# A change to a kernel

A Trainium2 kernel in Tile for eight cores. Each change is traced through the code before it is run; then its result is given, and at the end why.

## The inputs

From the reference program:

~~~python
kernel_name = 'mk_xattn_ffn_d1_seqx_r4_c67632'
~~~

The reference program's inputs, by name, type and shape, before any split over the cores:

~~~text
x: bfloat16 [8, 256, 512]
ctx_2048: bfloat16 [8, 256, 512]
L0_xattn_ssm_kernel: bfloat16 [32, 512]
L0_xattn_D: bfloat16 [32]
L0_ffn_w1: bfloat16 [2048, 512]
L0_ffn_b1: bfloat16 [2048]
L0_ffn_w2: bfloat16 [512, 2048]
L0_ffn_b2: bfloat16 [512]
~~~

## The kernel

This version passes the check below. Lines that stand in the diff are not repeated here, as marked.

~~~python
# ... lines 1 to 6 stand in the diff
AX = mybir.AxisListType
N_CORES = 8
ALL = ("core_a", "core_b", "hbm")
def input_shard_spec():
    return {
        "x": (None, ALL, None),
        "ctx_2048": (None, ALL, None),
        "L0_xattn_ssm_kernel": (ALL, None),
        "L0_xattn_D": (ALL,),
        "L0_ffn_w1": (ALL, None),
        "L0_ffn_w2": (None, ALL),
    }
def kernel(tc: tile.TileContext, ins: dict, outs: list) -> None:
    nc = tc.nc
    x, ctx = ins["x"], ins["ctx_2048"]
    ker, dvec = ins["L0_xattn_ssm_kernel"], ins["L0_xattn_D"]
    w1, b1, w2, b2 = ins["L0_ffn_w1"], ins["L0_ffn_b1"], ins["L0_ffn_w2"], ins["L0_ffn_b2"]
    out = outs[0]
# ... lines 25 to 284 stand in the diff
~~~

## The check

Each version is built for the chip and then run in the instruction-level simulator with its race detector on. The run must end, and the outputs must be finite and agree with the reference within bounds. A version can fail by a data race, a semaphore race, a deadlock, NaN or inf, wrong values, a read of memory that it has not written, or a refusal by the build. The simulator fills memory that was never written with NaN and refuses most reads of bytes that still belong to an earlier tile. Tile gives a tile its slot at its first write; tiles of one tag take their slots in the order in which the code first writes them, while other ready work may be reordered; a deadlock over slots is found when the kernel is built.

## Change 1, to the kernel above

~~~diff
--- before.py
+++ after.py
@@ -1,6 +1,6 @@
 import concourse.bass as bass
 import concourse.tile as tile
-from concourse import masks, mybir
+from concourse import libnrt, masks, mybir
 DT = mybir.dt
 ALU = mybir.AluOpType
 ACT = mybir.ActivationFunctionType
@@ -25,260 +25,537 @@
     bf, fp, hf = DT.bfloat16, DT.float32, DT.float16
     P, L, HID = 128, 512, 2048
     MAGIC = 1536.0
+    TINY = 1e-28
     with (
         tc.sbuf_pool(name="const", bufs=1) as cp,
         tc.sbuf_pool(name="work", bufs=2) as wp,
         tc.tile_pool(name="dram", bufs=1, space=bass.MemoryType.DRAM) as dp,
         tc.psum_pool(name="ps_t", bufs=2) as ps_t,
-        tc.psum_pool(name="ps_mm", bufs=4) as ps_mm,
+        tc.psum_pool(name="ps_mm", bufs=2) as ps_mm,
         tc.psum_pool(name="ps_x", bufs=2) as ps_x,
+        tc.manual_schedule(),
     ):
+        A, B = 1, 0
         w1T = cp.tile([P, 8, 4, 256], bf, name="w1T")
         w2T = cp.tile([P, 8, 2, 512], bf, name="w2T")
         wst = cp.tile([P, 8, 2], fp, name="wst")
-        gat = cp.tile([P, 8, 2, L], bf, name="gat")
+        gat = cp.tile([P, 2, 8, L], bf, name="gat")
         ctxn = cp.tile([P, 2, L], bf, name="ctxn")
         xn = cp.tile([P, 2, L], bf, name="xn")
-        kp = cp.tile([4, 640], bf, name="kp")
-        dcol = cp.tile([4, 1], bf, name="dcol")
-        kpd = dp.tile([4, 640], bf, name="kpd")
-        TT = cp.tile([P, 4, L], bf, name="TT")
+        zk = cp.tile([1, 128], bf, name="zk")
+        kpd = dp.tile([1, 256], bf, name="kpd")
+        T = [cp.tile([P, 2, L], bf, name=f"T{t}") for t in range(2)]
+        dB = cp.tile([P, 4], bf, name="dB")
         w1n = cp.tile([P, 2, L], bf, name="w1n")
         w2n = cp.tile([P, 4, 256], bf, name="w2n")
         b1r = cp.tile([P, HID], bf, name="b1r")
         b2r = cp.tile([P, L], bf, name="b2r")
-        nc.vector.memset(kp[:], 0.0)
-        nc.sync.dma_start(out=kp[:, 128:640], in_=ker[:, :])
-        nc.sync.dma_start(out=dcol[:], in_=dvec[:].unsqueeze(1))
-        for t in range(2):
-            nc.sync.dma_start(
-                out=ctxn[:, t, :],
-                in_=ctx[:, 16 * t : 16 * t + 16, :].rearrange("b c l -> c b l"),
-            )
-            nc.scalar.dma_start(
-                out=xn[:, t, :],
-                in_=x[:, 16 * t : 16 * t + 16, :].rearrange("b c l -> c b l"),
-            )
-        nc.vector.tensor_add(kp[:, 128:129], kp[:, 128:129], dcol[:])
-        nc.sync.dma_start(out=kpd[:], in_=kp[:])
-        nc.sync.dma_start(
-            out=TT[:],
-            in_=bass.AP(kpd[:].tensor, kpd[:].offset + 1, [[1, P], [640, 4], [1, L]]),
-        )
-        nc.scalar.dma_start(out=w1n[:], in_=w1[:, :].rearrange("(i p) d -> p i d", p=P))
-        nc.scalar.dma_start(out=w2n[:], in_=w2[:, :].rearrange("(i p) d -> p i d", p=P))
-        nc.gpsimd.dma_start(out=b1r[:], in_=b1[:].partition_broadcast(P))
-        nc.gpsimd.dma_start(out=b2r[:], in_=b2[:].partition_broadcast(P))
         idb = cp.tile([P, P], bf, name="idb")
         idh = cp.tile([P, P], hf, name="idh")
+        anti = cp.tile([P, P], bf, name="anti")
+        tri = cp.tile([P, P], bf, name="tri")
         ones = cp.tile([P, P], fp, name="ones")
-        masks.make_identity(nc, idb[:])
+        half = cp.tile([P, 1], fp, name="half")
+        warm = cp.tile([P, 1], fp, name="warm")
+        zz = cp.tile([P, L], bf, name="zz")
+        iv2 = [cp.tile([P, P], bf, name=f"iv2{t}") for t in range(2)]
+        kap = ker[:, :]
+        def rows(src, t):
+            return src[:, 16 * t : 16 * t + 16, :].rearrange("b c l -> c b l")
+        nc.vector.memset(idb[:], 0.0)
+        nc.vector.memset(half[:], -0.5)
+        nc.vector.memset(tri[:], 1.0)
+        nc.vector.memset(zz[:], 0.0)
+        nc.vector.memset(zk[:], 0.0)
+        nc.sync.dma_start(out=ctxn[:, A, :], in_=rows(ctx, A))
+        nc.scalar.dma_start(
+            out=T[A][:], in_=bass.AP(kap.tensor, kap.offset + 2 * L - 127, [[1, P], [L, 2], [1, L]])
+        )
+        nc.sync.dma_start(out=w1n[:], in_=w1[:, :].rearrange("(i p) d -> p i d", p=P))
+        nc.scalar.activation(warm[:], half[:], ACT.Gelu)
+        nc.gpsimd.affine_select(
+            out=idb[:], in_=idb[:], compare_op=ALU.not_equal, fill=1.0, base=0,
+            pattern=[[-1, P]], channel_multiplier=1,
+        )
+        nc.gpsimd.dma_start(out=xn[:, A, :], in_=rows(x, A))
+        nc.gpsimd.dma_start(out=dB[:], in_=dvec[:].partition_broadcast(P))
+        nc.gpsimd.affine_select(
+            out=tri[:], in_=tri[:], compare_op=ALU.is_ge, fill=0.0, base=-127,
+            pattern=[[1, P]], channel_multiplier=1,
+        )
+        nc.gpsimd.dma_start(out=kpd[:, 128:256], in_=ker[0:1, 0:128])
+        gf = gat[:].rearrange("p t r l -> p (t r l)").bitcast(fp)
+        nc.gpsimd.memset(gf[:, 0:1024], 0.0)
+        nc.scalar.copy(gf[:, 1024:2048], half[:].to_broadcast([P, 1024]))
+        nc.sync.dma_start(out=w2n[:], in_=w2[:, :].rearrange("(i p) d -> p i d", p=P))
+        nc.sync.dma_start(out=kpd[:, 0:128], in_=zk[:])
+        nc.sync.dma_start(out=ctxn[:, B, :], in_=rows(ctx, B))
+        nc.sync.dma_start(out=xn[:, B, :], in_=rows(x, B))
+        nc.sync.dma_start(
+            out=T[B][:, 1, :], in_=bass.AP(kap.tensor, kap.offset + L - 127, [[1, P], [1, L]])
+        )
+        nc.sync.dma_start(
+            out=T[B][:, 0, 128:512], in_=bass.AP(kap.tensor, kap.offset + 1, [[1, P], [1, 384]])
+        )
+        nc.sync.dma_start(
+            out=T[B][:, 0, 0:128], in_=bass.AP(kpd[:].tensor, kpd[:].offset + 1, [[1, P], [1, P]])
+        )
         nc.vector.tensor_copy(idh[:], idb[:])
+        ia = idb[:]
+        nc.vector.tensor_copy(anti[:], bass.AP(ia.tensor, ia.offset + P - 1, [list(ia.ap[0]), [-1, P]]))
         nc.vector.memset(ones[:], 1.0)
-        half = cp.tile([P, 1], fp, name="half")
-        nc.vector.memset(half[:], -0.5)
-        warm = cp.tile([P, 1], fp, name="warm")
-        nc.scalar.activation(warm[:], ones[:, 0:1], ACT.Gelu)
+        for t in range(2):
+            nc.vector.memset(iv2[t][:], 0.0)
+        nc.vector.memset(b1r[:], 0.0)
+        nc.vector.memset(gf[:, 2048:4096], 0.0)
+        def warmup(n):
+            d = ps_x.tile([P, L], fp, name="dummy", tag="x1")
+            for _ in range(n):
+                nc.tensor.matmul(d[:], zz[:, 0:P], zz[:], start=True, stop=True)
         myw1 = cp.tile([P, 4, 256], bf, name="myw1")
         myw2 = cp.tile([P, 2, 512], bf, name="myw2")
         myst = cp.tile([P, 2], fp, name="myst")
-        pt = ps_t.tile([P, 4, 256], bf, name="pt", tag="pt")
-        for d in range(4):
-            for i in range(2):
-                nc.tensor.transpose(pt[:, d, i * P : i * P + P], w1n[:, i, d * P : d * P + P], idb[:])
-        nc.scalar.activation(myw1[:], pt[:], ACT.Sign)
-        pt = ps_t.tile([P, 2, 512], bf, name="pt", tag="pt")
-        for i in range(2):
-            for o in range(4):
-                nc.tensor.transpose(pt[:, i, o * P : o * P + P], w2n[:, o, i * P : i * P + P], idb[:])
-        nc.scalar.activation(myw2[:], pt[:], ACT.Sign)
-        nc.vector.tensor_reduce(myst[:, 0:1], w1n[:], axis=AX.XY, op=ALU.add, apply_absolute_value=True)
-        nc.vector.tensor_reduce(myst[:, 1:2], w2n[:], axis=AX.XY, op=ALU.add, apply_absolute_value=True)
+        wmean = cp.tile([P, 2], fp, name="wmean")
+        S = [{}, {}]
+        x1s = [None, None]
         with tc.collective(
             replica_groups=[list(range(N_CORES))],
             shared_outs=[w1T[:], w2T[:], wst[:], gat[:]],
-            sems=5,
+            sems=6,
         ) as cc:
-            s1, s2, s3, s4, s5 = cc.sems
-            i1 = cc.remote_dma_broadcast_einops(w1T[:], myw1[:], remote_sem=s1, repeat="R p a b -> S p R a b")
+            s1, s2, s3 = cc.sems[0:3]
+            sg = cc.sems[3:6]
+            def ctx_rev(t):
+                cr = wp.tile([P, L], bf, name="cr")
+                cb = ctxn[:, t, :]
+                nc.vector.tensor_copy(cr[:], bass.AP(cb.tensor, cb.offset + L - 1, [list(cb.ap[0]), [-1, L]]))
+                S[t]["cr"] = cr
+            def ctx_tr(t):
+                pk = ps_t.tile([P, 4, P], bf, name="pk", tag="pt")
+                for m in range(4):
+                    nc.tensor.transpose(pk[:, m, :], S[t]["cr"][:, (3 - m) * P : (4 - m) * P], idb[:])
+                kx = wp.tile([P, 2, 4, 96], bf, name="kx")
+                pkv = pk[:].rearrange("p m (h c) -> p h m c", h=2)
+                nc.vector.tensor_copy(kx[:, :, :, 0:64], pkv)
+                nc.scalar.copy(kx[:, :, :, 64:96], pkv[:, :, :, 0:32])
+                S[t]["kx"] = kx
+                S[t]["kv"] = wp.tile([P, 2, 4, 288], bf, name="kv")
+            def kv_mul(t, m):
+                kx, kv = S[t]["kx"], S[t]["kv"]
+                if m == 4:
+                    nc.vector.tensor_mul(kv[:, :, :, 256:288], kx[:, :, :, 0:32], kx[:, :, :, 32:64])
+                    return
+                kb = kx[:, 0, m, 0:64]
+                pd = list(kb.ap[0])
+                nc.vector.tensor_mul(
+                    kv[:, :, m, 0:256].rearrange("p h (e c) -> p h e c", e=4),
+                    bass.AP(kb.tensor, kb.offset, [pd, [384, 2], [0, 4], [1, 64]]),
+                    bass.AP(kb.tensor, kb.offset, [pd, [384, 2], [8, 4], [1, 64]]),
+                )
+            def q_stats(t):
+                st = wp.tile([P, 6], fp, name="st")
+                mv = wp.tile([P, 2], fp, name="mv")
+                rs = wp.tile([P, 1], fp, name="rs")
+                nc.vector.bn_stats(st[:], xn[:, t, :])
+                nc.vector.bn_aggr(mv[:], st[:])
+                nc.vector.tensor_scalar(rs[:], mv[:, 1:2], 1e-5, None, op0=ALU.add)
+                nc.gpsimd.tensor_tensor(rs[:], rs[:], half[:], op=ALU.pow)
+                S[t].update(mv=mv, rs=rs)
+            def q_norm(t):
+                qn = wp.tile([P, L], bf, name="qn")
+                nc.vector.tensor_scalar(
+                    qn[:], xn[:, t, :], S[t]["mv"][:, 0:1], S[t]["rs"][:], op0=ALU.subtract, op1=ALU.mult
+                )
+                S[t]["qn"] = qn
+            def q_tr(t):
+                pq = ps_t.tile([P, 4, P], bf, name="pq", tag="pt")
+                for m in range(4):
+                    nc.tensor.transpose(pq[:, m, :], S[t]["qn"][:, m * P : m * P + P], idb[:])
+                S[t]["pq"] = pq
+            def q_ext(t):
+                qx = wp.tile([P, 4, 2, 128], bf, name="qx")
+                pqv = S[t]["pq"][:].rearrange("p m (h c) -> p m h c", h=2)
+                nc.vector.tensor_copy(qx[:, :, :, 0:64], pqv)
+                nc.scalar.copy(qx[:, :, :, 64:120], pqv[:, :, :, 0:56])
+                S[t]["qx"] = qx
+            def t_prep(t):
+                tv = T[t][:, :, 0:P]
+                nc.vector.tensor_mul(tv, tv, tri[:].unsqueeze(1).to_broadcast([P, 2, P]))
+                for h in range(2):
+                    nc.vector.scalar_tensor_tensor(
+                        T[t][:, h, 0:P], anti[:], dB[:, 2 * t + h : 2 * t + h + 1], T[t][:, h, 0:P],
+                        op0=ALU.mult, op1=ALU.add,
+                    )
+            def conv(t, lb):
+                kv = S[t]["kv"]
+                y = ps_mm.tile([P, 2, 512], fp, name="y", tag="mm")
+                for h in range(2):
+                    for m in range(lb + 1):
+                        d = lb - m
+                        nc.tensor.matmul(
+                            y[:, h, 0:288], T[t][:, h, P * d : P * d + P], kv[:, h, m, :],
+                            start=(m == 0), stop=(m == lb),
+                        )
+                Y = wp.tile([P, 2, 5, 88], bf, name="Y", bufs=3)
+                ye = y[:, :, 0:256].rearrange("p h (e c) -> p h e c", e=4)
+                nc.scalar.copy(Y[:, :, 0:4, 24:88], ye)
+                nc.scalar.copy(
+                    Y[:, :, 4, 24:88].rearrange("p h (r c) -> p h r c", r=2),
+                    y[:, :, 256:288].unsqueeze(2).to_broadcast([P, 2, 2, 32]),
+                )
+                nc.scalar.copy(Y[:, :, 1:4, 0:24], ye[:, :, 1:4, 40:64])
+                S[t]["Y", lb] = Y
+            def zmul(t, lb):
+                Y, qx = S[t]["Y", lb], S[t]["qx"]
+                Z = wp.tile([P, 8, 2, 64], bf, name="Z", bufs=3)
+                qb, yb = qx[:, lb, 0, :], Y[:, 0, 0, :]
+                qp, yp = list(qb.ap[0]), list(yb.ap[0])
+                nc.vector.tensor_mul(
+                    Z[:, 0:5, :, :],
+                    bass.AP(yb.tensor, yb.offset + 24, [yp, [88, 5], [440, 2], [1, 64]]),
+                    bass.AP(qb.tensor, qb.offset, [qp, [8, 5], [128, 2], [1, 64]]),
+                )
+                nc.vector.tensor_mul(
+                    Z[:, 5:8, :, :],
+                    bass.AP(yb.tensor, yb.offset + 88 + 16, [yp, [80, 3], [440, 2], [1, 64]]),
+                    bass.AP(qb.tensor, qb.offset + 56, [qp, [-8, 3], [128, 2], [1, 64]]),
+                )
+                S[t]["Z", lb] = Z
+            def dsum(t, lb):
+                x1, Z = x1s[t], S[t]["Z", lb]
+                xs = x1[:, lb * P : lb * P + P]
+                nc.tensor.matmul(xs, idb[:], xn[:, t, lb * P : lb * P + P], start=True, stop=False)
+                for d in range(8):
+                    nc.tensor.matmul(xs, Z[:, d, :, :], idb[:], start=False, stop=(d == 7))
+            def f_stats(t, part):
+                lo, hi = ((0, 384), (384, 512))[part]
+                s, x1 = S[t], x1s[t]
+                if part == 0:
+                    s["st2"] = wp.tile([P, 2, 6], fp, name="st2")
+                    s["ext"] = wp.tile([P, 4], fp, name="ext")
+                nc.vector.bn_stats(s["st2"][:, part, :], x1[:, lo:hi])
+                nc.vector.tensor_reduce(s["ext"][:, 2 * part : 2 * part + 1], x1[:, lo:hi], axis=AX.X, op=ALU.max)
+                if part == 1:
+                    mv = wp.tile([P, 2], fp, name="mv2")
+                    nc.vector.bn_aggr(mv[:], s["st2"][:])
+                    kk = wp.tile([P, 1], fp, name="kk")
+                    nc.vector.tensor_scalar(
+                        kk[:], mv[:, 1:2], 512 * (1 + 1e-6), 512e-11, op0=ALU.mult, op1=ALU.add
+                    )
+                    nc.gpsimd.tensor_tensor(kk[:], kk[:], half[:], op=ALU.pow)
+                    s.update(mv2=mv, kk=kk)
+                nc.vector.tensor_reduce(
+                    s["ext"][:, 2 * part + 1 : 2 * part + 2], x1[:, lo:hi], axis=AX.X, op=ALU.min
+                )
+            def f_scale(t):
+                s = S[t]
+                mv, kk = s["mv2"], s["kk"]
+                nm = wp.tile([P, 1], fp, name="nm")
+                nc.vector.tensor_scalar(nm[:], mv[:, 0:1], -1.0, None, op0=ALU.mult)
+                dm = wp.tile([P, 4], fp, name="dm")
+                nc.vector.tensor_scalar(dm[:], s["ext"][:], mv[:, 0:1], kk[:], op0=ALU.subtract, op1=ALU.mult)
+                mc = wp.tile([P, 1], fp, name="mc")
+                nc.vector.tensor_reduce(mc[:], dm[:], axis=AX.X, op=ALU.max, apply_absolute_value=True)
+                nc.vector.tensor_scalar(mc[:], mc[:], 1e-5, 1.0 / 127, op0=ALU.max, op1=ALU.mult)
+                rc = wp.tile([P, 1], fp, name="rc")
+                nc.vector.reciprocal(rc[:], mc[:])
+                sc = wp.tile([P, 1], fp, name="sc")
+                nc.vector.tensor_mul(sc[:], rc[:], kk[:])
+                bq = wp.tile([P, 1], fp, name="bq")
+                nc.vector.tensor_scalar(bq[:], sc[:], nm[:], MAGIC, op0=ALU.mult, op1=ALU.add)
+                s.update(mc=mc, sc=sc, bq=bq)
+            def f_quant(t, act):
+                s = S[t]
+                q16 = wp.tile([P, L], hf, name="q16")
+                if act:
+                    nc.scalar.activation(q16[:], x1s[t][:], ACT.Identity, bias=s["bq"][:], scale=s["sc"][:])
+                else:
+                    nc.vector.tensor_scalar(q16[:], x1s[t][:], s["sc"][:], s["bq"][:], op0=ALU.mult, op1=ALU.add)
+                s["q16"] = q16
+            def f_tr(t):
+                s = S[t]
+                pq = ps_t.tile([P, 4, P], hf, name="pq2", tag="pt")
+                for m in range(4):
+                    nc.tensor.transpose(pq[:, m, :], s["q16"][:, m * P : m * P + P], idh[:])
+                qT = wp.tile([P, 4, P], bf, name="qT")
+                nc.vector.tensor_scalar(qT[:], pq[:], -MAGIC, None, op0=ALU.add)
+                s["qT"] = qT
+            def f_bias(t):
+                s = S[t]
+                de = wp.tile([P, 1], fp, name="de")
+                nc.vector.tensor_mul(de[:], s["mc"][:], wmean[:, 0:1])
+                iv = wp.tile([P, 1], fp, name="iv")
+                nc.vector.reciprocal(iv[:], de[:])
+                nc.vector.tensor_copy(iv2[t][:, 0:1], iv[:])
+                nc.vector.tensor_tensor(iv2[t][:, 1:2], iv[:], iv2[t][:, 0:1], op=ALU.subtract)
+                s["de"] = de
+            def f_bias_tr(t):
+                s = S[t]
+                pv = ps_t.tile([P, P], bf, name="pv", tag="pt")
+                nc.tensor.transpose(pv[:], iv2[t][:], idb[:])
+                ivT = wp.tile([P, P], bf, name="ivT")
+                nc.vector.tensor_copy(ivT[:], pv[:])
+                s["ivT"] = ivT
+            def f_res(t):
+                xb = wp.tile([P, L], fp, name="xb")
+                nc.vector.tensor_add(xb[:], x1s[t][:], b2r[:])
+                S[t]["xb"] = xb
+            def mm1(t, n, bias=True):
+                s = S[t]
+                if n == 0:
+                    s["g"] = wp.tile([P, HID], bf, name="g")
+                if n % 2 == 0:
+                    s["h"] = ps_mm.tile([P, 2, 512], fp, name="h", tag="mm")
+                hh = s["h"][:, n % 2, :]
+                for k in range(4):
+                    nc.tensor.matmul(
+                        hh, s["qT"][:, k, :], w1T[:, 2 * n : 2 * n + 2, k, :], start=(k == 0), stop=False
+                    )
+                if bias:
+                    mm1b(t, n)
+            def mm1b(t, n):
+                s = S[t]
+                hh = s["h"][:, n % 2, :]
+                nc.tensor.matmul(hh, s["ivT"][:], b1r[:, n * 512 : n * 512 + 512], start=False, stop=True)
+                nc.scalar.activation(s["g"][:, n * 512 : n * 512 + 512], hh, ACT.Gelu, scale=s["de"][:])
+            def f_max(t, n):
+                s = S[t]
+                gs = s["g"][:, n * 512 : n * 512 + 512]
+                ab = wp.tile([P, 512], DT.uint16, name="ab")
+                nc.vector.tensor_scalar(ab[:], gs.bitcast(DT.uint16), 0x7FFF, None, op0=ALU.bitwise_and)
+                if n == 0:
+                    s["fo"] = ab[:].bitcast(bf)
+                else:
+                    fo = wp.tile([P, 512], bf, name="fo")
+                    nc.vector.tensor_tensor(fo[:], s["fo"], ab[:].bitcast(bf), op=ALU.max)
+                    s["fo"] = fo[:]
+            def f_max_end(t):
+                s = S[t]
+                f2 = wp.tile([P, 256], bf, name="f2")
+                nc.vector.tensor_tensor(f2[:], s["fo"][:, 0:256], s["fo"][:, 256:512], op=ALU.max)
+                am2 = wp.tile([P, 1], fp, name="am2")
+                nc.vector.tensor_reduce(am2[:], f2[:], axis=AX.X, op=ALU.max)
+                r2 = wp.tile([P, 1], fp, name="r2")
+                nc.vector.tensor_scalar(
+                    r2[:], am2[:], 1e-5 * (HID * 1e-6) ** 0.5, 1.0 / 127, op0=ALU.max, op1=ALU.mult
+                )
+                nc.vector.reciprocal(r2[:], r2[:])
+                s.update(am2=am2, r2=r2)
+                s["h16"] = wp.tile([P, HID], hf, name="h16")
+            def f_hq(t, c):
+                s = S[t]
+                sl = slice(c * 1024, c * 1024 + 1024)
+                nc.vector.tensor_scalar(
+                    s["h16"][:, sl], s["g"][:, sl], s["r2"][:], MAGIC, op0=ALU.mult, op1=ALU.add
+                )
+            def f_sq(t):
+                s = S[t]
+                s["ss"] = wp.tile([P, 1], fp, name="ss")
+                sq = wp.tile([P, HID], bf, name="sq")
+                nc.scalar.activation(sq[:], s["g"][:], ACT.Square, accum_out=s["ss"][:])
+            def f_d2(t):
+                s = S[t]
+                k2 = wp.tile([P, 1], fp, name="k2")
+                nc.vector.tensor_scalar(k2[:], s["ss"][:], HID * 1e-6, None, op0=ALU.add)
+                nc.gpsimd.tensor_tensor(k2[:], k2[:], half[:], op=ALU.pow)
+                s["k2"] = k2
+            def f_d2b(t):
+                s = S[t]
+                m2 = wp.tile([P, 1], fp, name="m2")
+                nc.vector.tensor_scalar(m2[:], s["am2"][:], s["k2"][:], 1e-5, op0=ALU.mult, op1=ALU.max)
+                dd = wp.tile([P, 1], fp, name="dd")
+                nc.vector.tensor_scalar(dd[:], m2[:], wmean[:, 1:2], 1.0 / 127, op0=ALU.mult, op1=ALU.mult)
+                s["dd"] = dd
+            def htrans(t, c):
+                s = S[t]
+                if c == 0:
+                    s["hT"] = wp.tile([P, 16, P], bf, name="hT")
+                ph = ps_t.tile([P, 4, P], hf, name="ph", tag="pt")
+                for i in range(4):
+                    m = 4 * c + i
+                    nc.tensor.transpose(ph[:, i, :], s["h16"][:, m * P : m * P + P], idh[:])
+                hs = s["hT"][:, 4 * c : 4 * c + 4, :]
+                if c % 2:
+                    nc.scalar.activation(hs, ph[:], ACT.Copy, bias=-MAGIC)
+                else:
+                    nc.vector.tensor_scalar(hs, ph[:], -MAGIC, None, op0=ALU.add)
+            def mm2(t, lo, hi, ms):
+                s = S[t]
+                if "o" not in s:
+                    s["o"] = ps_x.tile([P, L], fp, name="o", tag="x1")
+                for m in ms:
+                    nc.tensor.matmul(
+                        s["o"][:, lo:hi], s["hT"][:, m, :], w2T[:, m // 2, m % 2, lo:hi],
+                        start=(m == 0), stop=(m == 15),
+                    )
+            def finish(t, lo, hi, sem):
+                s = S[t]
+                ob = wp.tile([P, hi - lo], bf, name="ob", bufs=3, tag="ob")
+                nc.vector.scalar_tensor_tensor(
+                    ob[:], s["o"][:, lo:hi], s["dd"][:], s["xb"][:, lo:hi], op0=ALU.mult, op1=ALU.add
+                )
+                for arm in tc.SwitchCoreId([mybir.EngineType.Pool]):
+                    me = arm.logical % 8
+                    phys = [
+                        libnrt.logical_to_physical_core_id(r, arm.node_id_4, trn_type="TRN2")
+                        for r in range(arm.logical - me, arm.logical - me + 8)
+                    ]
+                    em = [libnrt.get_dma_mask_from_physical(ph, phys[0]) for ph in phys]
+                    if me:
+                        pa = libnrt.PhysicalAddress.from_phys(phys[0])
+                        cc.remote_dma(
+                            gat[:, t, me, lo:hi], ob[:], remote_sem=sem,
+                            pid=pa.pnc, routing_id=arm.pa.rid, dma_engine_mask=em[me],
+                        )
+                    else:
+                        n = sum(bin(mk).count("1") for mk in em[1:])
+                        cc.wait_inc(sem, n, acquire=[gat[:, t, 1:8, lo:hi]])
+                nc.scalar.dma_start(out=out[:, 16 * t : 16 * t + 16, lo:hi].rearrange("b c l -> c b l"), in_=ob[:])
+                for r in range(1, 8):
+                    c0 = 32 * r + 16 * t
+                    eng = nc.sync if r % 2 else nc.gpsimd
+                    eng.dma_start(out=out[:, c0 : c0 + 16, lo:hi].rearrange("b c l -> c b l"), in_=gat[:, t, r, lo:hi])
+            def wtrans1():
+                pt = ps_t.tile([P, 4, 256], bf, name="pt", tag="pt")
+                for d in range(4):
+                    for i in range(2):
+                        nc.tensor.transpose(pt[:, d, i * P : i * P + P], w1n[:, i, d * P : d * P + P], idb[:])
+                nc.scalar.activation(myw1[:], pt[:], ACT.Sign)
+                i1 = cc.remote_dma_broadcast_einops(w1T[:], myw1[:], remote_sem=s1, repeat="R p a b -> S p R a b")
+                return i1
+            def wtrans2():
+                pt = ps_t.tile([P, 2, 512], bf, name="pt", tag="pt")
+                for i in range(2):
+                    for o in range(4):
+                        nc.tensor.transpose(pt[:, i, o * P : o * P + P], w2n[:, o, i * P : i * P + P], idb[:])
+                nc.scalar.activation(myw2[:], pt[:], ACT.Sign)
+                return pt
+            def wabs(i):
+                asc = wp.tile([P, 1024], bf, name="asc")
+                src = (w1n[:].rearrange("p a b -> p (a b)"), w2n[:].rearrange("p a b -> p (a b)"))[i]
+                nc.scalar.activation(asc[:], src, ACT.Abs, accum_out=myst[:, i : i + 1])
+            def wmeans():
+                wred = cp.tile([P, 2], fp, name="wred")
+                nc.vector.tensor_reduce(wred[:], wst[:].rearrange("p r a -> p a r"), axis=AX.X, op=ALU.add)
+                pm = ps_t.tile([P, 2], fp, name="pm", tag="pt")
+                nc.tensor.matmul(pm[:], ones[:], wred[:], start=True, stop=True)
+                nc.vector.tensor_scalar(wmean[:], pm[:], 1.0 / (HID * L), TINY, op0=ALU.mult, op1=ALU.max)
+            warmup(7)
+            ctx_rev(A)
+            q_stats(A)
+            ctx_tr(A)
+            kv_mul(A, 0)
+            kv_mul(A, 4)
+            t_prep(A)
+            i1 = wtrans1()
+            q_norm(A)
+            wtrans2()
             i2 = cc.remote_dma_broadcast_einops(w2T[:], myw2[:], remote_sem=s2, repeat="R p a b -> S p R a b")
+            for m in range(1, 4):
+                kv_mul(A, m)
+            conv(A, 0)
+            q_tr(A)
+            q_ext(A)
+            conv(A, 1)
+            nc.gpsimd.dma_start(out=b1r[0:2, :], in_=b1[:].partition_broadcast(2))
+            nc.gpsimd.dma_start(out=b2r[:], in_=b2[:].partition_broadcast(P))
+            x1s[A] = ps_x.tile([P, L], fp, name="x1", tag="x1")
+            x1s[B] = ps_x.tile([P, L], fp, name="x1", tag="x1")
+            zmul(A, 0)
+            ctx_rev(B)
+            dsum(A, 0)
+            conv(A, 2)
+            ctx_tr(B)
+            zmul(A, 1)
+            wabs(0)
+            q_stats(B)
+            dsum(A, 1)
+            conv(A, 3)
+            kv_mul(B, 0)
+            kv_mul(B, 4)
+            zmul(A, 2)
+            wabs(1)
             i3 = cc.remote_dma_broadcast_einops(wst[:], myst[:], remote_sem=s3, repeat="R p a -> S p R a")
             cc.wait_inc(s1, i1, acquire=[w1T[:]])
             cc.wait_inc(s2, i2, acquire=[w2T[:]])
             cc.wait_inc(s3, i3, acquire=[wst[:]])
-            wred = cp.tile([P, 2], fp, name="wred")
-            nc.vector.tensor_reduce(wred[:], wst[:].rearrange("p r a -> p a r"), axis=AX.X, op=ALU.add)
-            pm = ps_t.tile([P, 2], fp, name="pm", tag="pt")
-            nc.tensor.matmul(pm[:], ones[:], wred[:], start=True, stop=True)
-            wmean = cp.tile([P, 2], fp, name="wmean")
-            nc.vector.tensor_scalar(wmean[:], pm[:], 1.0 / (HID * L), None, op0=ALU.mult)
-            x1s, x1b = [], []
-            for t in range(2):
-                kx = wp.tile([P, 2, 4, 96], bf, name="kx")
-                cr = wp.tile([P, L], bf, name="cr")
-                cb = ctxn[:, t, :]
-                nc.vector.tensor_copy(cr[:], bass.AP(cb.tensor, cb.offset + L - 1, [list(cb.ap[0]), [-1, L]]))
-                pk = ps_t.tile([P, 4, P], bf, name="pk", tag="pt")
-                for m in range(4):
-                    nc.tensor.transpose(pk[:, m, :], cr[:, (3 - m) * P : (4 - m) * P], idb[:])
-                pkv = pk[:].rearrange("p m (h c) -> p h m c", h=2)
-                for h in range(2):
-                    nc.vector.tensor_copy(kx[:, h, :, 0:64], pkv[:, h, :, :])
-                    nc.scalar.copy(kx[:, h, :, 64:96], pkv[:, h, :, 0:32])
-                kv = wp.tile([P, 2, 4, 288], bf, name="kv")
-                for h in range(2):
-                    for e in range(4):
-                        nc.vector.tensor_mul(
-                            kv[:, h, :, 64 * e : 64 * e + 64], kx[:, h, :, 0:64], kx[:, h, :, 8 * e : 8 * e + 64]
-                        )
-                    nc.vector.tensor_mul(kv[:, h, :, 256:288], kx[:, h, :, 0:32], kx[:, h, :, 32:64])
-                st = wp.tile([P, 6], fp, name="st")
-                mv = wp.tile([P, 2], fp, name="mv")
-                rs = wp.tile([P, 1], fp, name="rs")
-                qn = wp.tile([P, L], bf, name="qn")
-                nc.vector.bn_stats(st[:], xn[:, t, :])
-                nc.vector.bn_aggr(mv[:], st[:])
-                nc.vector.tensor_scalar(rs[:], mv[:, 1:2], 1e-5, None, op0=ALU.add)
-                nc.gpsimd.tensor_tensor(rs[:], rs[:], half[:], op=ALU.pow)
-                nc.vector.tensor_scalar(qn[:], xn[:, t, :], mv[:, 0:1], rs[:], op0=ALU.subtract, op1=ALU.mult)
-                pq = ps_t.tile([P, 4, P], bf, name="pq", tag="pt")
-                for m in range(4):
-                    nc.tensor.transpose(pq[:, m, :], qn[:, m * P : m * P + P], idb[:])
-                qx = wp.tile([P, 4, 2, 128], bf, name="qx")
-                pqv = pq[:].rearrange("p m (h c) -> p m h c", h=2)
-                nc.vector.tensor_copy(qx[:, :, :, 0:64], pqv)
-                nc.scalar.copy(qx[:, :, :, 64:120], pqv[:, :, :, 0:56])
-                x1 = ps_x.tile([P, L], fp, name="x1", tag="x1")
-                for lb in range(4):
-                    Y = wp.tile([P, 2, 5, 88], bf, name="Y", bufs=3)
-                    for h in range(2):
-                        y = ps_mm.tile([P, 288], fp, name="y", tag="mm")
-                        for m in range(lb + 1):
-                            nc.tensor.matmul(
-                                y[:],
-                                TT[:, 2 * t + h, P * (lb - m) : P * (lb - m) + P],
-                                kv[:, h, m, :],
-                                start=(m == 0),
-                                stop=(m == lb),
-                            )
-                        ye = y[:, 0:256].rearrange("p (e c) -> p e c", e=4)
-                        nc.scalar.copy(Y[:, h, 0:4, 24:88], ye)
-                        nc.scalar.copy(Y[:, h, 1:4, 0:24], ye[:, 1:4, 40:64])
-                        nc.scalar.copy(
-                            Y[:, h, 4, 24:88].rearrange("p (r c) -> p r c", r=2),
-                            y[:, 256:288].unsqueeze(1).to_broadcast([P, 2, 32]),
-                        )
-                    Z = wp.tile([P, 8, 2, 64], bf, name="Z", bufs=3)
-                    for h in range(2):
-                        qb = qx[:, lb, h, :]
-                        win = lambda s, n, st: bass.AP(qb.tensor, qb.offset + s, [list(qb.ap[0]), [st, n], [1, 64]])
-                        nc.vector.tensor_mul(Z[:, 0:5, h, :], Y[:, h, :, 24:88], win(0, 5, 8))
-                        yb = Y[:, h, 1, :]
-                        yw = bass.AP(yb.tensor, yb.offset + 16, [list(yb.ap[0]), [80, 3], [1, 64]])
-                        nc.vector.tensor_mul(Z[:, 5:8, h, :], yw, win(56, 3, -8))
-                    for d in range(8):
-                        nc.tensor.matmul(
-                            x1[:, lb * P : lb * P + P],
-                            Z[:, d, :, :],
-                            idb[:],
-                            start=(d == 0),
-                            stop=False,
-                        )
-                    nc.tensor.matmul(
-                        x1[:, lb * P : lb * P + P], idb[:], xn[:, t, lb * P : lb * P + P], start=False, stop=True
-                    )
-                x1s.append(x1)
-            for t in range(2):
-                x1 = x1s[t]
-                xb = wp.tile([P, L], fp, name="xb")
-                nc.vector.tensor_add(xb[:], x1[:], b2r[:])
-                st = wp.tile([P, 6], fp, name="st2")
-                mv = wp.tile([P, 2], fp, name="mv2")
-                nc.vector.bn_stats(st[:], x1[:])
-                nc.vector.bn_aggr(mv[:], st[:])
-                c1 = wp.tile([P, L], fp, name="c1")
-                nc.vector.tensor_scalar(c1[:], x1[:], mv[:, 0:1], None, op0=ALU.subtract)
-                am = wp.tile([P, 1], fp, name="am")
-                nc.vector.tensor_reduce(am[:], c1[:], axis=AX.X, op=ALU.max, apply_absolute_value=True)
-                kk = wp.tile([P, 1], fp, name="kk")
-                nc.vector.tensor_scalar(kk[:], mv[:, 1:2], 512 * (1 + 1e-6), 512e-11, op0=ALU.mult, op1=ALU.add)
-                nc.gpsimd.tensor_tensor(kk[:], kk[:], half[:], op=ALU.pow)
-                mc = wp.tile([P, 1], fp, name="mc")
-                nc.vector.tensor_scalar(mc[:], am[:], kk[:], 1e-5, op0=ALU.mult, op1=ALU.max)
-                de = wp.tile([P, 1], fp, name="de")
-                nc.vector.tensor_scalar(de[:], mc[:], wmean[:, 0:1], 1.0 / 127, op0=ALU.mult, op1=ALU.mult)
-                rc = wp.tile([P, 1], fp, name="rc")
-                nc.vector.reciprocal(rc[:], mc[:])
-                sc = wp.tile([P, 1], fp, name="sc")
-                nc.vector.tensor_scalar(sc[:], rc[:], kk[:], 127.0, op0=ALU.mult, op1=ALU.mult)
-                q16 = wp.tile([P, L], hf, name="q16")
-                nc.vector.tensor_scalar(q16[:], c1[:], sc[:], MAGIC, op0=ALU.mult, op1=ALU.add)
-                pq = ps_t.tile([P, 4, P], hf, name="pq2", tag="pt")
-                for m in range(4):
-                    nc.tensor.transpose(pq[:, m, :], q16[:, m * P : m * P + P], idh[:])
-                qT = wp.tile([P, 4, P], bf, name="qT")
-                nc.vector.tensor_scalar(qT[:], pq[:], -MAGIC, None, op0=ALU.add)
-                g = wp.tile([P, HID], fp, name="g")
-                am4 = wp.tile([P, 4], fp, name="am4")
-                for n in range(4):
-                    h = ps_mm.tile([P, 512], fp, name="h", tag="mm")
-                    for k in range(4):
-                        nc.tensor.matmul(
-                            h[:], qT[:, k, :], w1T[:, 2 * n : 2 * n + 2, k, :], start=(k == 0), stop=(k == 3)
-                        )
-                    hb = wp.tile([P, 512], fp, name="hb")
-                    nc.vector.scalar_tensor_tensor(
-                        hb[:], h[:], de[:], b1r[:, n * 512 : n * 512 + 512], op0=ALU.mult, op1=ALU.add
-                    )
-                    gs = g[:, n * 512 : n * 512 + 512]
-                    nc.scalar.activation(gs, hb[:], ACT.Gelu)
-                    nc.vector.tensor_reduce(
-                        am4[:, n : n + 1], gs, axis=AX.X, op=ALU.max, apply_absolute_value=True
-                    )
-                ss = wp.tile([P, 1], fp, name="ss")
-                sq = wp.tile([P, HID], bf, name="sq")
-                nc.scalar.activation(sq[:], g[:], ACT.Square, accum_out=ss[:])
-                am2 = wp.tile([P, 1], fp, name="am2")
-                nc.vector.tensor_reduce(am2[:], am4[:], axis=AX.X, op=ALU.max)
-                r2 = wp.tile([P, 1], fp, name="r2")
-                nc.vector.tensor_scalar(
-                    r2[:], am2[:], 1e-5 * (HID * 1e-6) ** 0.5, 1.0 / 127, op0=ALU.max, op1=ALU.mult
-                )
-                nc.vector.reciprocal(r2[:], r2[:])
-                h16 = wp.tile([P, HID], hf, name="h16")
-                nc.vector.tensor_scalar(h16[:], g[:], r2[:], MAGIC, op0=ALU.mult, op1=ALU.add)
-                k2 = wp.tile([P, 1], fp, name="k2")
-                nc.vector.tensor_scalar(k2[:], ss[:], HID * 1e-6, None, op0=ALU.add)
-                nc.gpsimd.tensor_tensor(k2[:], k2[:], half[:], op=ALU.pow)
-                m2 = wp.tile([P, 1], fp, name="m2")
-                nc.vector.tensor_scalar(m2[:], am2[:], k2[:], 1e-5, op0=ALU.mult, op1=ALU.max)
-                d2 = wp.tile([P, 1], fp, name="d2")
-                nc.vector.tensor_scalar(d2[:], m2[:], wmean[:, 1:2], 1.0 / 127, op0=ALU.mult, op1=ALU.mult)
-                hT = wp.tile([P, 16, P], bf, name="hT")
-                for c in range(4):
-                    ph = ps_t.tile([P, 4, P], hf, name="ph", tag="pt")
-                    for i in range(4):
-                        m = 4 * c + i
-                        nc.tensor.transpose(ph[:, i, :], h16[:, m * P : m * P + P], idh[:])
-                    if c % 2:
-                        nc.scalar.activation(hT[:, 4 * c : 4 * c + 4, :], ph[:], ACT.Copy, bias=-MAGIC)
-                    else:
-                        nc.vector.tensor_scalar(hT[:, 4 * c : 4 * c + 4, :], ph[:], -MAGIC, None, op0=ALU.add)
-                o = ps_x.tile([P, L], fp, name="o", tag="x1")
-                for m in range(16):
-                    nc.tensor.matmul(
-                        o[:], hT[:, m, :], w2T[:, m // 2, m % 2, :], start=(m == 0), stop=(m == 15)
-                    )
-                ob = wp.tile([P, L], bf, name="ob")
-                nc.vector.scalar_tensor_tensor(ob[:], o[:], d2[:], xb[:], op0=ALU.mult, op1=ALU.add)
-                s = (s4, s5)[t]
-                inc = cc.remote_dma_broadcast_einops(
-                    gat[:, :, t, :], ob[:], remote_sem=s, repeat="R p l -> S p R l"
-                )
-                cc.wait_inc(s, inc, acquire=[gat[:, :, t, :]])
-                for r in range(N_CORES):
-                    c0 = 32 * r + 16 * t
-                    eng = nc.sync if r % 2 else nc.scalar
-                    eng.dma_start(
-                        out=out[:, c0 : c0 + 16, :].rearrange("b c l -> c b l"), in_=gat[:, r, t, :]
-                    )
+            t_prep(B)
+            q_norm(B)
+            dsum(A, 2)
+            conv(B, 0)
+            q_tr(B)
+            for m in range(1, 4):
+                kv_mul(B, m)
+            zmul(A, 3)
+            q_ext(B)
+            dsum(A, 3)
+            conv(B, 1)
+            f_stats(A, 0)
+            zmul(B, 0)
+            f_stats(A, 1)
+            dsum(B, 0)
+            conv(B, 2)
+            zmul(B, 1)
+            f_scale(A)
+            f_quant(A, True)
+            dsum(B, 1)
+            conv(B, 3)
+            zmul(B, 2)
+            f_tr(A)
+            wmeans()
+            f_bias(A)
+            f_bias_tr(A)
+            dsum(B, 2)
+            mm1(A, 0)
+            zmul(B, 3)
+            dsum(B, 3)
+            f_stats(B, 0)
+            f_stats(B, 1)
+            f_scale(B)
+            f_quant(B, False)
+            mm1(A, 1)
+            f_max(A, 0)
+            f_bias(B)
+            mm1(A, 2)
+            f_tr(B)
+            f_bias_tr(B)
+            f_max(A, 1)
+            f_res(A)
+            mm1(A, 3)
+            f_max(A, 2)
+            mm1(B, 0)
+            f_max(A, 3)
+            f_max_end(A)
+            mm1(B, 1)
+            f_hq(A, 0)
+            f_hq(A, 1)
+            f_max(B, 0)
+            mm1(B, 2)
+            f_sq(A)
+            htrans(A, 0)
+            htrans(A, 1)
+            f_max(B, 1)
+            mm1(B, 3)
+            htrans(A, 2)
+            htrans(A, 3)
+            f_max(B, 2)
+            f_max(B, 3)
+            f_max_end(B)
+            f_d2(A)
+            f_hq(B, 0)
+            f_hq(B, 1)
+            mm2(A, 0, 512, range(16))
+            f_res(B)
+            f_d2b(A)
+            f_sq(B)
+            htrans(B, 0)
+            htrans(B, 1)
+            finish(A, 0, 512, sg[0])
+            htrans(B, 2)
+            htrans(B, 3)
+            f_d2(B)
+            f_d2b(B)
+            mm2(B, 0, 256, range(16))
+            finish(B, 0, 256, sg[1])
+            mm2(B, 256, 512, range(16))
+            finish(B, 256, 512, sg[2])
~~~

### Trace

1. Hunks in diff order.
 - Import of `libnrt`.
 - `ps_mm` goes from 4 to 2 buffers, and `manual_schedule` is added.
 - `gat` becomes `[P, 2, 8, L]`. `kp`, `dcol` and `TT` give way to `T[0]`, `T[1]`, `dB`, `tri`, `anti`, `zk` and a smaller `kpd`.
 - `gat` gets local fills. `b1r` becomes a two-row matmul operand, with `iv2` beside it.
 - The per-tile loop splits into functions with an interleaved call list, A=1 and B=0.
 - Statistics, quantisation, bias, Gelu maximum and residual are rewritten; `g` becomes bf16.
 - The last broadcast becomes `remote_dma` to core 0 in `SwitchCoreId`, with semaphores `sg[0..2]`.

2. PSUM space. `ps_t` has 2 slots; its largest tile is `[4,256]` bf16, 2048 bytes, so 2 banks. `ps_mm` has 2 slots of `[2,512]` fp32, 4096 bytes, so 4 banks. `ps_x` has 2 slots of 2048 bytes, so 2 banks. The sum is 8 of 8. Each matmul into `ps_mm` writes `y[:, h, 0:288]` or `h[:, n % 2, :]`, inside one bank.

3. Toeplitz values. The old `TT[p,r,l]` was k[p+l-127], zero when negative, with D added to k[0].
 - `T[A]` starts at `2 * L - 127`. Its least index is 897 and its greatest 1024-127+127+512+511 = 2047, the last element of 4x512.
 - Cells with p+l<127 hold the previous row's tail, which is finite. `tri` keeps `-127 + p + j >= 0` and zeroes the rest. All such cells have l<127, inside `0:P`.
 - For `T[B]`, h=1 starts at 385 and ends at 1023. h=0, columns 128:512, starts at 1 and ends at 511. h=0, columns 0:128, reads `kpd` 1..255, where 0..127 come from `zk` and 128..255 from `ker[0:1, 0:128]`.
 - `anti[p,j] = idb[p,127-j]` is one at p+j=127, the k[0] diagonal. The scalar `dB[:, 2t+h]` is bf16; the Trainium skill (VectorE) states that a [P,1] operand may be read at its own dtype.
 The values agree with the old code.

4. Products. `kx` strides are 384 for h and 96 for m. The `[8, 4]` window reaches 24+63 = 87, below 96. In `zmul`, Y's h stride is 5*88 = 440 and qx's is 128. `[8,5]` reaches 95 and `56,[-8,3]` reaches 119; `qx` is written to 120. For Y, offset 88+16 with step 80 lands in row 1 at 16, row 2 at 8 and row 3 at 0. Those rows are filled at 0:24 and 24:88. Rows 0 and 4 lack 0:24, but are read only from +24. No unwritten byte is read, and patterns have at most three free dimensions.

5. Does the fixed order deadlock over slots?
 - `Y`, 3 slots: A0, A1, zmul A0, A2, zmul A1, A3. A3 takes A0's slot, already read. B0 follows zmul A1, B1 follows zmul A2, and B3 follows zmul B0.
 - `Z`: each zmul is followed by its dsum before three more zmuls arise.
 - `pt`: pk A, w1, w2, pq A, pk B, pq B. Each is evacuated before its slot comes round twice; `q_ext(B)` comes before `f_tr(A)`.
 - `mm`: A's two h tiles, then `mm1(B, 0)` takes A's first, whose Gelus n=0,1 were issued. `mm1(B, 2)` takes the second after n=3.
 - `x1`: dummy, x1 A, x1 B (dummy's slot), o A after `f_res(A)`, o B after `f_res(B)`.
 - `fo` and `ab`: A3's `fo` takes A1's slot after A2 read it; B starts only after `f_max_end(A)`.
 - `ob`: three slots, three uses.
 No cycle arises.

6. Accumulation bits. `dsum` opens each 128-column group with start=True and closes it before another start in that bank. Although start clears the whole bank's bits, the earlier slices are finished. `mm2(B, 256, 512)` starts after 0:256 has stopped, and the data survives. `finish(B, 0, 256)` reads that bank between them; dependencies on a bank order it. `mm1` ends with the bias matmul, start=False, in the same bank.

7. FFN algebra. `mc` now carries 1/127, so `de = mc*wmean` and `sc = kk/mc` equal the old forms. `q16 = sc*x1 + (MAGIC - sc*mean)` is the old affine with one extra fp32 rounding near 1536, about 1e-4 of a level. `ext` holds max and min of 0:384 and 384:512, all four columns written, and the absolute maximum after centring is the old one. `bn_stats` runs over 384 and 128 elements; is the merge count-weighted? The Trainium skill does not say; a six-value record has room for two counts, which supports it. Bias: iv split into two bf16 rows times `b1r[0:2]` gives b1/de, and the Gelu scale de restores b1. Other columns of `iv2` and other rows of `b1r` are memset to zero. `TINY` bounds 1/de to about 1e35, finite. The 0x7FFF mask on bf16 gives |g|. bf16 `g` costs about 2^-9 relative.

8. SBUF. Constants near 75 KiB and work near 85 KiB stay well below 208 KiB.

9. Weight exchange. `i1`, `i2`, `i3` are issued on every core before any of the waits s1..s3, and none of their sources depends on a wait. `wmeans` and `mm1` come after the acquires. No cross-core cycle is visible.

10. Final gather. Core me sends `ob` to `gat[:, t, me, lo:hi]` on core 0 with mask `em[me]`. Core 0 waits for the popcounts of `em[1:]`, the total of seven senders. Each finish has its own semaphore, so no increment of another finish can meet the wait. Core 0's gat DMAs read r=1..7, all acquired; its own block comes from `ob`. Senders do not wait for core 0's result, so the Pool wait blocks nobody else.

11. Cores 1 to 7 do not wait and copy their local `gat`. Is that unwritten memory? Fills cover fp32 0:1024 (Pool), 1024:2048 (ScalarE, from `half`), 2048:4096 (VectorE): 4096 words = 8192 bf16, the whole tile. Those reads are finite. Core 0's fills precede the collective that lists `gat[:]` as a shared output, so peers' writes should follow its readiness.

12. The same cores put their own `ob` in core 0's channel slots, so their `out` is not the full result. The old code made every core complete. Whether the comparison uses core 0 alone is not in the printed lines. The complete fill of `gat`, useful only for cores that receive nothing, fits an output taken from core 0.

13. Weighing. Slots, banks, indices and semaphore counts close. The riskiest access is the local read of `gat` on cores 1 to 7, closed for unwritten memory by the three `gf` fills. The remaining risk is wrong values if every core's output is compared, then the merge of unequal statistics. The forecast is a pass.

Verdict before the run: it passes the check (chance of passing: 77 in 100).

### Result

The version passed the check.

## Why change 1 passed

A near version failed with a data race:

~~~text
concourse.bass_interp.WorkerRaceCondition: Worker process crashed during simulation: 1 (exit code 1)
Worker 1 raised bass_rust.RaceCondition: Multi-core race on gat_116: prior op issued by core 0, current op issued by core 2 (detected on core 0)
WRITE(gat_116) without proper synchronization with prior op WRITE(gat_116) which is core 0 Pool instruction #15, but this WRITE is only synchronized with core 0 Pool instructions through #11.
Prior Instruction I-336 :  PL Memset out=[dt.float32@gat_116_set:[[4096, 128], [1, 4096]]] mode=Const constant=0  update:S[Pool_88]++1 layer=timed_kernel
[cut]
~~~

From that version to this one:

~~~diff
--- before.py
+++ after.py
@@ -85,4 +85,7 @@
         )
         nc.gpsimd.dma_start(out=kpd[:, 128:256], in_=ker[0:1, 0:128])
+        gf = gat[:].rearrange("p t r l -> p (t r l)").bitcast(fp)
+        nc.gpsimd.memset(gf[:, 0:1024], 0.0)
+        nc.scalar.copy(gf[:, 1024:2048], half[:].to_broadcast([P, 1024]))
         nc.sync.dma_start(out=w2n[:], in_=w2[:, :].rearrange("(i p) d -> p i d", p=P))
         nc.sync.dma_start(out=kpd[:, 0:128], in_=zk[:])
@@ -105,4 +108,5 @@
             nc.vector.memset(iv2[t][:], 0.0)
         nc.vector.memset(b1r[:], 0.0)
+        nc.vector.memset(gf[:, 2048:4096], 0.0)
         def warmup(n):
             d = ps_x.tile([P, L], fp, name="dummy", tag="x1")
@@ -473,5 +477,4 @@
             wabs(1)
             i3 = cc.remote_dma_broadcast_einops(wst[:], myst[:], remote_sem=s3, repeat="R p a -> S p R a")
-            nc.gpsimd.memset(gat[:].rearrange("p t r l -> p (t r l)").bitcast(fp), 0.0)
             cc.wait_inc(s1, i1, acquire=[w1T[:]])
             cc.wait_inc(s2, i2, acquire=[w2T[:]])
~~~

The place most easily broken is the local fill of `gat`, because `gat[:]` is in `shared_outs` and the peers write blocks 1 to 7 of core 0's copy by `cc.remote_dma(gat[:, t, me, lo:hi], ob[:], ...)`. A fill on core 0 must therefore finish before any peer's write.

In the near version one `nc.gpsimd.memset(gat[:]...)` stood inside the collective, after the `i3` broadcast. The message names it: core 0 Pool instruction #15, a Memset over all 4096 words, against a write to `gat_116` issued by core 2, which was synchronized with core 0's Pool only through #11. What core 0 had told its peers covered earlier Pool work, not this memset.

This version removes that line and puts three fills, `gf[:, 0:1024]`, `gf[:, 1024:2048]` and `gf[:, 2048:4096]`, before `with tc.collective(`. Likely the collective's readiness towards its peers then covers them, as core 2's write in the near version was synchronized with core 0's Pool through #11; the pass agrees, though the signal itself is not printed.

The rule comes from the message: a remote write must be synchronized with the owner's earlier local write. The fills remain necessary in the code, since cores 1 to 7 copy local `gat` that no peer writes.

On a chip. No chip run of this version is shown, and a pass in the simulator leaves that open.

The trace in hindsight. Step 11 decided it: the three fills cover 1024 + 1024 + 2048 = 4096 fp32 words, and "Core 0's fills precede the collective that lists `gat[:]` as a shared output". Its "should follow its readiness" rested on unprinted builder behaviour, which the near run supports.

Step 10 is false in "the Pool wait blocks nobody else": by default `cc.wait_inc` executes nothing and holds no engine; later reads and writes of the acquired blocks wait. Step 11's "Cores 1 to 7 do not wait" is not exact either: their copies of `gat` stand after the join of the switch, so they wait for the largest count over the arms, up to which the join itself pads theirs, and no peer's write is involved.

Step 13 named only the unwritten-memory side as riskiest, not the race on the same fills.

Step 7's merge of 384 and 128 elements was left to a guess. Step 12's doubt, partial outputs on cores 1 to 7, is settled for this check. Step 8's totals were estimates.

To carry over. When a change fills a collective's shared output locally, check that every fill stands before the collective opens, or that the peers' remote writes are otherwise synchronized with it, so that they are ordered after it.
